# A change to a kernel

A Trainium2 kernel in Tile for eight cores. Each change is traced through the code before it is run; then its result is given, and at the end why.

## The inputs

From the reference program:

~~~python
kernel_name = 'mk_seq_postln_d1_jaxref_r4_67778f'
~~~

The reference program's inputs, by name, type and shape, before any split over the cores:

~~~text
L0_attn_x: bfloat16 [8, 512, 256]
L0_attn_Wqkv: bfloat16 [256, 768]
L0_attn_Wo: bfloat16 [256, 256]
L0_attn_bo: bfloat16 [256]
L0_ffn_ln1_w: bfloat16 [256]
L0_ffn_ln1_b: bfloat16 [256]
L0_ffn_w_qkv: bfloat16 [256, 768]
L0_ffn_w_proj: bfloat16 [256, 256]
L0_ffn_ln2_w: bfloat16 [256]
L0_ffn_ln2_b: bfloat16 [256]
L0_ffn_gate_w: bfloat16 [256, 8]
L0_ffn_gate_b: bfloat16 [8]
L0_ffn_w1: bfloat16 [8, 256, 1024]
L0_ffn_w2: bfloat16 [8, 1024, 256]
~~~

## The kernel

This version passes the check below.

~~~python
import math
import numpy as np
import concourse.bass as bass
from concourse import mybir
A = mybir.ActivationFunctionType
ALU = mybir.AluOpType
AX = mybir.AxisListType
BF = mybir.dt.bfloat16
FP = mybir.dt.float16
F32 = mybir.dt.float32
I32 = mybir.dt.int32
T, D, H, HD, E, HID = 512, 256, 16, 16, 8, 1024
NT = T // 128
CORES = ("core_a", "core_b", "hbm")
def input_shard_spec():
    return {"L0_attn_x": (CORES, None, None)}
def _tables():
    half = HD // 2
    inv = 1.0 / 10000.0 ** (np.arange(half, dtype=np.float32) / np.float32(half))
    tok = np.arange(T, dtype=np.float32).reshape(128, NT).T.reshape(-1)
    ang = tok[None, :] * inv[:, None]
    c, s = np.cos(ang), np.sin(ang)
    ct = np.concatenate([c, c], 0)
    st = np.concatenate([-s, s], 0)
    return np.concatenate([np.tile(ct, (8, 1)), np.tile(st, (8, 1))], 1).astype(np.float32)
def kernel(tc, ins, outs):
    nc = tc.nc
    p = np.arange(128)
    blk = (p[:, None] // 16 == p[None, :] // 16).astype(np.float32)
    tri = (p[:, None] < p[None, :]).astype(np.float32)
    eye = np.eye(128, dtype=np.float32)
    mask = np.stack([(p // 16) % 2 == 0, (p // 16) % 2 == 1], 1).astype(np.float32)
    rev = np.tile(E - np.arange(E, dtype=np.float32), (128, 1))
    pj = p[:, None] + 128.0 * np.arange(4)[None, :]
    rope_d = nc.inline_tensor(_tables().astype(mybir.dt.np(BF)), name="rope_d")
    mats_d = nc.inline_tensor(np.concatenate([eye, blk, tri], 1).astype(mybir.dt.np(BF)), name="mats_d")
    eyef_d = nc.inline_tensor(np.concatenate([eye, mask, rev, pj], 1).astype(np.float32), name="eyef_d")
    iota_d = nc.inline_tensor(np.concatenate([np.tile(1.0 + np.arange(T), (128, 1)), eye], 1).astype(np.float16), name="iota_d")
    EPS = 1e-5
    with tc.sbuf_pool(name="w", bufs=1) as wp, tc.sbuf_pool(name="a", bufs=1) as ap, tc.sbuf_pool(name="r", bufs=3) as rp:
        mats = wp.tile([128, 3, 128], BF, name="mats")
        nc.sync.dma_start(out=mats[:, 0:2], in_=mats_d[:, 0:256].rearrange("p (a b) -> p a b", a=2))
        x = wp.tile([128, NT, D], BF, name="x")
        xv = ins["L0_attn_x"][0].rearrange("(p t) d -> p t d", t=NT)
        nc.scalar.dma_start(out=x[:, 0:2], in_=xv[:, 0:2])
        wqkv = wp.tile([128, 2, 3 * D], BF, name="wqkv")
        wv = ins["L0_attn_Wqkv"][:, :].rearrange("(k p) n -> p k n", p=128)
        nc.sync.dma_start(out=wqkv[:, :, 0:512], in_=wv[:, :, 0:512])
        identb, blkones, trib = mats[:, 0, :], mats[:, 1, :], mats[:, 2, :]
        rope = wp.tile([128, 2, T], BF, name="rope")
        nc.scalar.dma_start(out=x[:, 2:4], in_=xv[:, 2:4])
        nc.sync.dma_start(out=rope[:], in_=rope_d[:].rearrange("p (a b) -> p a b", a=2))
        eyef = wp.tile([128, 142], F32, name="eyef")
        nc.scalar.dma_start(out=eyef[:], in_=eyef_d[:])
        identf, revc, pjc = eyef[:, 0:128], eyef[:, 130:138], eyef[:, 138:142]
        nc.sync.dma_start(out=wqkv[:, :, 512:768], in_=wv[:, :, 512:768])
        nc.sync.dma_start(out=mats[:, 2], in_=mats_d[:, 256:384])
        iotah = wp.tile([128, T + 128], FP, name="iotah")
        nc.sync.dma_start(out=iotah[:], in_=iota_d[:])
        iota, eyeh = iotah[:, 0:T], iotah[:, T:T + 128]
        wo = wp.tile([128, 2, D], BF, name="wo")
        nc.sync.dma_start(out=wo[:], in_=ins["L0_attn_Wo"][:, :].rearrange("(k p) n -> p k n", p=128))
        bo = wp.tile([1, D], BF, name="bo")
        nc.sync.dma_start(out=bo[:], in_=ins["L0_attn_bo"][:].rearrange("(o n) -> o n", o=1))
        lnrow = wp.tile([8, 128], BF, name="lnrow")
        for i, n in enumerate(("ln1_w", "ln1_b", "ln2_w", "ln2_b")):
            nc.sync.dma_start(out=lnrow[2 * i:2 * i + 2, :], in_=ins["L0_ffn_" + n][:].rearrange("(k p) -> k p", p=128))
        wqkv2 = wp.tile([128, 2, 3 * D], BF, name="wqkv2")
        nc.sync.dma_start(out=wqkv2[:], in_=ins["L0_ffn_w_qkv"][:, :].rearrange("(k p) n -> p k n", p=128))
        wpj = wp.tile([128, 2, D], BF, name="wpj")
        nc.sync.dma_start(out=wpj[:], in_=ins["L0_ffn_w_proj"][:, :].rearrange("(k p) n -> p k n", p=128))
        gw = wp.tile([128, 2, E], BF, name="gw")
        nc.sync.dma_start(out=gw[:], in_=ins["L0_ffn_gate_w"][:, :].rearrange("(k p) n -> p k n", p=128))
        gb = wp.tile([1, E], BF, name="gb")
        nc.sync.dma_start(out=gb[:], in_=ins["L0_ffn_gate_b"][:].rearrange("(o n) -> o n", o=1))
        w1 = wp.tile([128, E, 2, HID], BF, name="w1")
        w2 = wp.tile([128, E, 8, D], BF, name="w2")
        for e in range(E):
            nc.sync.dma_start(out=w1[:, e], in_=ins["L0_ffn_w1"][e].rearrange("(k p) h -> p k h", p=128))
            nc.sync.dma_start(out=w2[:, e], in_=ins["L0_ffn_w2"][e].rearrange("(k p) h -> p k h", p=128))
        nc.scalar.preload_act_table_set("natural_log_exp_and_others")
        eps = wp.tile([128, 1], F32, name="eps")
        nc.vector.memset(eps[:], 1e-6)
        mhalf = wp.tile([128, 4], F32, name="mhalf")
        nc.gpsimd.memset(mhalf[:], -0.5)
        onesr = wp.tile([1, 128], BF, name="onesr")
        nc.vector.memset(onesr[:], 1.0)
        onesb = wp.tile([128, 128], BF, name="onesb")
        nc.gpsimd.memset(onesb[:], 1.0)
        onesh = wp.tile([128, 128], FP, name="onesh")
        nc.gpsimd.memset(onesh[:], 1.0)
        onesf = wp.tile([128, 128], F32, name="onesf")
        nc.gpsimd.memset(onesf[:], 1.0)
        onesm = wp.tile([128, 128], F32, name="onesm")
        nc.gpsimd.memset(onesm[:], 1.0 / D)
        one8 = wp.tile([128, E], F32, name="one8")
        nc.gpsimd.memset(one8[:], 1.0)
        cz = wp.tile([128, E + 1], F32, name="cz")
        nc.gpsimd.memset(cz[:], 0.0)
        vaug1, vaug2 = [], []
        for h in range(2):
            v_ = wp.tile([128, 2, H, 17], BF, name=f"vaug1_{h}")
            nc.gpsimd.memset(v_[:, :, :, 16:17], 1.0)
            vaug1.append(v_)
        for h in range(2):
            v_ = wp.tile([128, 2, H, 17], FP, name=f"vaug2_{h}")
            nc.gpsimd.memset(v_[:, :, :, 16:17], 1.0)
            vaug2.append(v_)
        wsw = wp.tile([128, 2, 2, 16, 2, 8], BF, name="wsw")
        wv4 = wqkv[:, :, 0:512].rearrange("p k (s h c i) -> p k s h c i", s=2, c=2, i=8)
        def swap(m, eng):
            hs = slice(8 * m, 8 * m + 8)
            for k in range(2):
                for c in range(2):
                    eng.tensor_copy(wsw[:, k, :, hs, c, :], wv4[:, k, :, hs, 1 - c, :])
        swap(0, nc.vector)
        swap(1, nc.gpsimd)
        wsw2 = wsw[:].rearrange("p k s h c i -> p k (s h c i)")
        rsum = ap.tile([128, 2, NT, H], F32, name="rsum")
        QUADS = [(m, par) for m in range(2) for par in range(2)]
        at_cm = tc.sbuf_pool(name="at", bufs=1)
        atp = at_cm.__enter__()
        x1 = atp.tile([128, NT, D], F32, name="x1")
        x2 = ap.tile([128, NT, D], F32, name="x2")
        x3 = ap.tile([128, NT, D], F32, name="x3")
        z2h = [ap.tile([128, 2, D], FP, name=f"z2h{h}") for h in range(2)]
        lnc = ap.tile([128, 8], F32, name="lnc")
        hT = [atp.tile([128, 2, 256], FP, name=f"hT{h}") for h in range(2)]
        xT = [atp.tile([128, 2, 256], BF, name=f"xT{h}") for h in range(2)]
        O1 = [atp.tile([128, 2, D], BF, name=f"O1_{h}") for h in range(2)]
        O2 = [atp.tile([128, 2, D], FP, name=f"O2_{h}") for h in range(2)]
        KQ = [[atp.tile([128, 2, 256], BF, name=f"k1_{m}{h}") for h in range(2)] for m in range(2)]
        KT = [[KQ[m][h][:, 0] for h in range(2)] for m in range(2)]
        QT = [[[atp.tile([128, 256], BF, name=f"q1_{m}{c}{h}") for h in range(2)] for c in range(2)] for m in range(2)]
        KT2 = [[atp.tile([128, 256], FP, name=f"k2_{m}{h}") for h in range(2)] for m in range(2)]
        QT2 = [[[atp.tile([128, 256], FP, name=f"q2_{m}{c}{h}") for h in range(2)] for c in range(2)] for m in range(2)]
        x1g = ap.tile([128, NT, E], F32, name="x1g")
        gpp = ap.tile([128, 2, E], F32, name="gpp")
        cbt = ap.tile([128, E], F32, name="cbt")
        wg = ap.tile([128, 2, 2, E], FP, name="wg")
        ohb = ap.tile([128, NT, E], BF, name="ohb")
        ps_cm = tc.psum_pool(name="ps", bufs=3)
        psp = ps_cm.__enter__()
        pm_cm = tc.psum_pool(name="pm", bufs=1)
        pmp = pm_cm.__enter__()
        def misc(shape, dt=F32):
            return pmp.tile(shape, dt, tag="m", name="m", bufs=1)
        def one(tag, shape, dt=F32):
            return (psp if tag == "s" else pmp).tile(shape, dt, tag=tag, name=tag, **({} if tag == "s" else {"bufs": 1}))
        def scores(KT, QT, ai, m, par, qh, kp):
            ss = [psp.tile([128, 2, 2, 256], F32, tag="s", name="s") for _ in range(2)]
            for kk in range(2):
                for g in range(4):
                    r = slice(32 * g, 32 * g + 32)
                    nc.tensor.matmul(ss[g // 2][:, g % 2, kk, :], KT[m][kp][r, kk * 128:(kk + 1) * 128], QT[m][par][qh][r, :], start=True, stop=True)
            out = []
            for u in range(2):
                P = atp.tile([128, 2, 2, 256], BF, tag="P", name="P", bufs=20)
                nc.scalar.activation(P[:], ss[u][:], A.Exp, scale=0.25)
                out.append(P)
            return out
        def values(Ps, V, O, ai, m, par, qh):
            av = one("av", [128, 2, 4, 17])
            rec = rp.tile([128, 2, 4], F32, tag="rec", name="rec")
            Ov = O[qh][:].rearrange("p t (m g c i) -> p t m g c i", m=2, c=2, i=16)
            for tt in range(2):
                for g in range(4):
                    h = m * 8 + 2 * g + par
                    for kt in range(NT):
                        nc.tensor.matmul(av[:, tt, g, :], Ps[kt // 2][g // 2][:, g % 2, kt % 2, tt * 128:(tt + 1) * 128], V[kt // 2][:, kt % 2, h, :], start=(kt == 0), stop=(kt == NT - 1))
                if tt == 0:
                    yield
            nc.vector.reciprocal(rec[:], av[:, :, :, 16])
            for tt in range(2):
                nc.vector.tensor_tensor(Ov[:, tt, m, :, par, :], av[:, tt, :, 0:16], rec[:, tt, :].unsqueeze(2).to_broadcast([128, 4, 16]), ALU.mult)
            den = rsum[:, ai].rearrange("p t (m c g) -> p t m c g", m=2, c=2)[:, 2 * qh:2 * qh + 2, m, par, :]
            nc.vector.tensor_copy(den, av[:, :, :, 16])
            yield
        def rsqrt(outp, inp):
            nc.gpsimd.tensor_tensor(outp, inp, mhalf[:, 0:inp.shape[1]], ALU.pow)
        def stats(mv, src):
            st = rp.tile([128, 6], F32, tag="st", name="st")
            nc.vector.bn_stats(st[:], src)
            nc.vector.bn_aggr(mv, st[:])
        def norm(out, src, mv, r):
            nc.vector.tensor_scalar(out, src, mv, r, ALU.subtract, ALU.mult)
        def xtr(h, tag):
            m_ = one(tag, [128, 2, 2, 128], BF)
            for k in range(2):
                for t in range(2):
                    nc.tensor.transpose(m_[:, k, t, :], x[:, 2 * h + t, k * 128:(k + 1) * 128], identb)
            nc.vector.tensor_copy(xT[h][:].rearrange("p a b -> p (a b)"), m_[:].rearrange("p k a b -> p (k a b)"))
        def prep(m, h, ta, tb):
            pA, pB = one(ta, [128, 2, 256]), one(tb, [128, 2, 256])
            for ps, w_ in ((pA, wqkv), (pB, wsw2)):
                for s_ in range(2):
                    off = (1 - s_) * 256 + m * 128
                    for k in range(2):
                        nc.tensor.matmul(ps[:, s_, :], w_[:, k, off:off + 128], xT[h][:, k, :], start=(k == 0), stop=(k == 1))
                yield
            rc = [rope[:, i, h * 256:(h + 1) * 256].unsqueeze(1).to_broadcast([128, 2, 256]) for i in range(2)]
            sq = rp.tile([128, 2, 256], BF, tag="sq", name="sq")
            if m == 0:
                nc.scalar.activation(sq[:], pA[:], A.Square)
            tt = rp.tile([128, 2, 2, 256], BF, tag="tt", name="tt")
            nc.vector.tensor_tensor(tt[:, 1], pB[:], rc[1], ALU.mult)
            nc.vector.tensor_tensor(tt[:, 0], pA[:], rc[0], ALU.mult)
            q = rp.tile([128, 2, 256], BF, tag="q", name="q")
            nc.vector.tensor_tensor(q[:], tt[:, 0], tt[:, 1], ALU.add)
            if m == 1:
                nc.gpsimd.tensor_tensor(sq[:], q[:], q[:], ALU.mult)
            ms = misc([128, 2, 256])
            nc.tensor.matmul(ms[:].rearrange("p a b -> p (a b)"), blkones, sq[:].rearrange("p a b -> p (a b)"), start=True, stop=True)
            l = rp.tile([128, 2, 256], F32, tag="l", name="l")
            nc.scalar.activation(l[:], ms[:], A.Ln, bias=eps[:, 0:1])
            rr = rp.tile([128, 2, 256], BF, tag="rr", name="rr")
            nc.scalar.activation(rr[:], l[:], A.Exp, scale=-0.5)
            kq = KQ[m][h]
            nc.vector.tensor_tensor(kq[:], q[:], rr[:], ALU.mult)
            for par in range(2):
                nc.vector.tensor_scalar(QT[m][par][h][:], kq[:, 1], eyef[:, 128 + par:129 + par], None, ALU.mult)
            yield
        def vproj(h):
            mv_ = misc([128, 2, D])
            for t in range(2):
                for k in range(2):
                    nc.tensor.matmul(mv_[:, t, :], xT[h][:, k, t * 128:(t + 1) * 128], wqkv[:, k, 512:768], start=(k == 0), stop=(k == 1))
            nc.vector.tensor_copy(vaug1[h][:, :, :, 0:16], mv_[:].rearrange("p t (h i) -> p t h i", h=H))
        def gate_prep():
            m_ = misc([128, 8], BF)
            nc.tensor.transpose(m_[:], lnrow[:], mats[0:8, 0, 0:8])
            nc.vector.tensor_copy(lnc[:], m_[:])
            mt = misc([128, 2, 2, 128], BF)
            for k in range(2):
                for c in range(2):
                    nc.tensor.transpose(mt[:, c, k, :], wpj[:, k, c * 128:(c + 1) * 128], identb)
            wt = rp.tile([128, 2, 2, 128], F32, tag="wt", name="wt", bufs=1)
            nc.vector.tensor_copy(wt[:], mt[:])
            yield
            gp = rp.tile([128, 2, E], F32, tag="gp", name="gp", bufs=1)
            gq = rp.tile([128, 2, E], F32, tag="gq", name="gq", bufs=1)
            for k in range(2):
                nc.vector.tensor_scalar(gp[:, k, :], gw[:, k, :], lnc[:, 4 + k:5 + k], None, ALU.mult)
                nc.vector.tensor_scalar(gq[:, k, :], gw[:, k, :], lnc[:, 6 + k:7 + k], None, ALU.mult)
            mg = misc([128, 2, E])
            for k in range(2):
                nc.tensor.matmul(mg[:, 0, :], onesm[:], gp[:, k, :], start=(k == 0), stop=(k == 1))
            for k in range(2):
                nc.tensor.matmul(mg[:, 1, :], onesf[:], gq[:, k, :], start=(k == 0), stop=False)
            nc.tensor.matmul(mg[:, 1, :], onesr[:], gb[:], start=False, stop=True)
            nc.vector.tensor_copy(cbt[:], mg[:, 1, :])
            for k in range(2):
                nc.vector.tensor_tensor(gpp[:, k, :], gp[:, k, :], mg[:, 0, :], ALU.subtract)
            yield
            mw = misc([128, 2, E])
            for k in range(2):
                for c in range(2):
                    nc.tensor.matmul(mw[:, k, :], wt[:, c, k, :], gpp[:, c, :], start=(c == 0), stop=(c == 1))
            nc.vector.tensor_copy(wg[:, 0], mw[:])
            nc.vector.tensor_tensor(wg[:, 1], mw[:], wg[:, 0], ALU.subtract)
            yield
        def post1(qh):
            t0 = 2 * qh
            u = misc([128, 2, D])
            mo = one("av", [128, 2, 2, 128], BF)
            nc.tensor.matmul(u[:, 0, :], identb, x[:, t0, :], start=True, stop=False)
            nc.tensor.matmul(u[:, 0, :], onesr[:], bo[:], start=False, stop=False)
            yield
            for tt in range(2):
                for k in range(2):
                    nc.tensor.transpose(mo[:, k, tt, :], O1[qh][:, tt, k * 128:(k + 1) * 128], identb)
            oT = rp.tile([128, 2, 2, 128], BF, tag="oT", name="oT")
            nc.vector.tensor_copy(oT[:], mo[:])
            yield
            for tt in range(2):
                if tt:
                    nc.tensor.matmul(u[:, 1, :], identb, x[:, t0 + 1, :], start=True, stop=False)
                    nc.tensor.matmul(u[:, 1, :], onesr[:], bo[:], start=False, stop=False)
                for k in range(2):
                    nc.tensor.matmul(u[:, tt, :], oT[:, k, tt, :], wo[:, k, :], start=False, stop=(k == 1))
            mv = rp.tile([128, 2, 2], F32, tag="mv", name="mv")
            for tt in range(2):
                stats(mv[:, tt, :], u[:, tt, :])
            vv = rp.tile([128, 4], F32, tag="vv", name="vv")
            rs = rp.tile([128, 4], F32, tag="rs", name="rs")
            nc.gpsimd.tensor_scalar(vv[:, 0:2], mv[:, :, 1], 1.0 + EPS, EPS * EPS, ALU.mult, ALU.add)
            rsqrt(rs[:, 0:2], vv[:, 0:2])
            nc.gpsimd.tensor_scalar(vv[:, 2:4], mv[:, :, 1], EPS, None, ALU.add)
            rsqrt(rs[:, 2:4], vv[:, 2:4])
            z = rp.tile([128, 2, D], FP, tag="z", name="z")
            for tt in range(2):
                norm(z[:, tt, :], u[:, tt, :], mv[:, tt, 0:1], rs[:, tt:tt + 1])
            yield
            mz = one("av", [128, 2, 2, 128], FP)
            for tt in range(2):
                for k in range(2):
                    nc.tensor.transpose(mz[:, k, tt, :], z[:, tt, k * 128:(k + 1) * 128], eyeh)
            for k in range(2):
                nc.vector.tensor_scalar(hT[qh][:, k, :], mz[:, k].rearrange("p a b -> p (a b)"), lnc[:, k:k + 1], lnc[:, 2 + k:3 + k], ALU.mult, ALU.add)
            for tt in range(2):
                norm(x1[:, t0 + tt, :], u[:, tt, :], mv[:, tt, 0:1], rs[:, 2 + tt:3 + tt])
            yield
            for m in range(2):
                ps = one("av" if m == 0 else "m", [128, 2, 256])
                for s_ in range(2):
                    off = (1 - s_) * 256 + m * 128
                    for k in range(2):
                        nc.tensor.matmul(ps[:, s_, :], wqkv2[:, k, off:off + 128], hT[qh][:, k, :], start=(k == 0), stop=(k == 1))
                nc.vector.tensor_copy(KT2[m][qh][:], ps[:, 0, :])
                for par in range(2):
                    nc.vector.tensor_scalar(QT2[m][par][qh][:], ps[:, 1, :], eyef[:, 128 + par:129 + par], None, ALU.mult)
                yield
            mv_ = misc([128, 2, D])
            for tt in range(2):
                for k in range(2):
                    nc.tensor.matmul(mv_[:, tt, :], hT[qh][:, k, tt * 128:(tt + 1) * 128], wqkv2[:, k, 512:768], start=(k == 0), stop=(k == 1))
            nc.vector.tensor_copy(vaug2[qh][:, :, :, 0:16], mv_[:].rearrange("p t (h i) -> p t h i", h=H))
            yield
        def x1gate(qh):
            t0 = 2 * qh
            mx_ = misc([128, 2, 2, 128])
            for tt in range(2):
                for k in range(2):
                    nc.tensor.transpose(mx_[:, k, tt, :], x1[:, t0 + tt, k * 128:(k + 1) * 128], identf)
            xf = rp.tile([128, 2, 2, 128], F32, tag="xf", name="xf", bufs=1)
            nc.vector.tensor_copy(xf[:], mx_[:])
            yield
            ml = misc([128, 2, E])
            for tt in range(2):
                for k in range(2):
                    nc.tensor.matmul(ml[:, tt, :], xf[:, k, tt, :], gpp[:, k, :], start=(k == 0), stop=(k == 1))
            nc.vector.tensor_copy(x1g[:, t0:t0 + 2, :], ml[:])
            yield
        def post2(qh):
            t0 = 2 * qh
            mo = misc([128, 2, 2, 128], FP)
            for tt in range(2):
                for k in range(2):
                    nc.tensor.transpose(mo[:, k, tt, :], O2[qh][:, tt, k * 128:(k + 1) * 128], eyeh)
            oT = rp.tile([128, 2, 2, 128], FP, tag="oT2", name="oT2")
            nc.vector.tensor_copy(oT[:], mo[:])
            yield
            u = misc([128, 2, D])
            for tt in range(2):
                for k in range(2):
                    nc.tensor.matmul(u[:, tt, :], oT[:, k, tt, :], wpj[:, k, :], start=(k == 0), stop=(k == 1))
            lp = one("av", [128, 2, E])
            for tt in range(2):
                for i, (k, c) in enumerate(((0, 0), (1, 0), (0, 1), (1, 1))):
                    nc.tensor.matmul(lp[:, tt, :], oT[:, k, tt, :], wg[:, c, k, :], start=(i == 0), stop=(i == 3))
            mv = rp.tile([128, 2, 2], F32, tag="mv", name="mv")
            for tt in range(2):
                nc.vector.tensor_tensor(x2[:, t0 + tt, :], u[:, tt, :], x1[:, t0 + tt, :], ALU.add)
                stats(mv[:, tt, :], x2[:, t0 + tt, :])
            vv = rp.tile([128, 4], F32, tag="vv", name="vv")
            nc.gpsimd.tensor_scalar(vv[:, 0:2], mv[:, :, 1], EPS, None, ALU.add)
            rs = rp.tile([128, 4], F32, tag="rs", name="rs")
            rsqrt(rs[:, 0:2], vv[:, 0:2])
            l1 = rp.tile([128, 2, E], F32, tag="l1", name="l1")
            nc.vector.tensor_tensor(l1[:], lp[:], x1g[:, t0:t0 + 2, :], ALU.add)
            lg = rp.tile([128, 2, E], F32, tag="lg", name="lg")
            for tt in range(2):
                nc.vector.scalar_tensor_tensor(lg[:, tt, :], l1[:, tt, :], rs[:, tt:tt + 1], cbt[:], ALU.mult, ALU.add)
            mx = rp.tile([128, 2], F32, tag="mx", name="mx")
            nc.vector.tensor_reduce(mx[:], lg[:], AX.X, ALU.max)
            oh = rp.tile([128, 2, E], F32, tag="oh", name="oh")
            for tt in range(2):
                nc.vector.scalar_tensor_tensor(oh[:, tt, :], lg[:, tt, :], mx[:, tt:tt + 1], revc, ALU.is_ge, ALU.mult)
            mi = rp.tile([128, 2], F32, tag="mi", name="mi")
            nc.vector.tensor_reduce(mi[:], oh[:], AX.X, ALU.max)
            nc.vector.tensor_tensor(ohb[:, t0:t0 + 2, :], revc.unsqueeze(1).to_broadcast([128, 2, E]), mi[:].unsqueeze(2).to_broadcast([128, 2, E]), ALU.is_equal)
            nc.gpsimd.tensor_tensor(x3[:, t0:t0 + 2, :], x2[:, t0:t0 + 2, :], x1[:, t0:t0 + 2, :], ALU.add)
            for tt in range(2):
                norm(z2h[qh][:, tt, :], x2[:, t0 + tt, :], mv[:, tt, 0:1], rs[:, tt:tt + 1])
            yield
        ET = mybir.EngineType
        ms_cm = tc.manual_schedule(engines={ET.PE})
        ms_cm.__enter__()
        Ps = {}
        U = [(0, m, par, qh) for qh in range(2) for m, par in QUADS] + [(1, m, par, qh) for qh in range(2) for m, par in QUADS]
        order = [(0, 0), (1, 0), (0, 1), (1, 1), (2, 0), (3, 0), (2, 1), (3, 1)]
        order += [(u, k) for u in range(4, 8) for k in range(2)]
        order += [(u, 0) for u in range(8, 12)] + [(u, 1) for u in range(8, 12)]
        order += [(u, k) for u in range(12, 16) for k in range(2)]
        def pair(n):
            u, kp = order[n]
            ai, m, par, qh = U[u]
            Ps.setdefault(u, []).append(scores((KT, KT2)[ai], (QT, QT2)[ai], ai, m, par, qh, kp))
        AVG = {}
        def av(u):
            if u not in AVG:
                ai, m, par, qh = U[u]
                AVG[u] = values(Ps[u], (vaug1, vaug2)[ai], (O1, O2)[ai], ai, m, par, qh)
            return AVG[u]
        def step(g, n=1):
            for _ in range(n):
                next(g, None)
        xtr(0, "m")
        p00, p01 = prep(0, 0, "s", "s"), prep(0, 1, "s", "av")
        step(p00, 2)
        xtr(1, "av")
        step(p00)
        step(p01, 3)
        p10, p11, gp = prep(1, 0, "m", "av"), prep(1, 1, "m", "av"), gate_prep()
        c0, c1 = post1(0), post1(1)
        g0, g1, d0, d1 = x1gate(0), x1gate(1), post2(0), post2(1)
        fill = {
            0: [(p10, 2)], 1: [(p10, 1)], 2: [(p11, 2)], 3: [(p11, 1)],
            4: [vproj], 5: [vproj, (gp, 1)], 6: [0, 0], 7: [1, 1, (gp, 1)],
            8: [2, 2, 3, 3], 9: [(c0, 2)], 10: [(c0, 1)], 11: [4, 4],
            12: [(c0, 1)], 13: [5, 5, (c0, 1)], 14: [(c0, 1), (gp, 1)], 15: [6, 6, (c1, 1)],
            16: [7, 7], 17: [(c1, 1)], 18: [(c1, 1)], 19: [(c0, 1), (c1, 2)],
            20: [(c1, 1)], 21: [(c1, 1)], 22: [8, 8, (g0, 1)], 23: [9, 9, (g0, 1)],
            24: [10, 10, 11, 11], 25: [(g1, 1)], 26: [(d0, 1), (g1, 1)], 27: [12, 12], 28: [(d0, 1)], 29: [13, 13],
            30: [], 31: [14, 14, 15, 15, (d1, 2)],
        }
        vh = [0, 1]
        for n in range(32):
            pair(n)
            for f in fill[n]:
                if f is vproj:
                    vproj(vh.pop(0))
                elif isinstance(f, int):
                    step(av(f))
                else:
                    step(*f)
        mc = misc([128, NT + 1, E])
        nc.tensor.matmul(mc[:, 0, :], trib, ohb[:, 0, :], start=True, stop=True)
        nc.tensor.matmul(mc[:, 1:5, :], onesb[:], ohb[:, 0:1, :].to_broadcast([128, 4, E]), start=True, stop=False)
        nc.tensor.matmul(mc[:, 2:5, :], onesb[:], ohb[:, 1:2, :].to_broadcast([128, 3, E]), start=False, stop=False)
        nc.tensor.matmul(mc[:, 1, :], trib, ohb[:, 1, :], start=False, stop=False)
        nc.tensor.matmul(mc[:, 3:5, :], onesb[:], ohb[:, 2:3, :].to_broadcast([128, 2, E]), start=False, stop=False)
        nc.tensor.matmul(mc[:, 4, :], onesb[:], ohb[:, 3, :], start=False, stop=False)
        nc.tensor.matmul(mc[:, 2, :], trib, ohb[:, 2, :], start=False, stop=False)
        nc.tensor.matmul(mc[:, 3, :], trib, ohb[:, 3, :], start=False, stop=True)
        ms_cm.__exit__(None, None, None)
        cnt = ap.tile([1, E], I32, name="cnt")
        nc.vector.tensor_scalar(cnt[:], mc[0:1, NT, :], 1.0, None, ALU.max)
        posE = ap.tile([128, NT, E], F32, name="posE")
        nc.vector.scalar_tensor_tensor(posE[:], mc[:, 0:NT, :], 1.0, ohb[:], ALU.add, ALU.mult)
        nc.vector.tensor_copy(cz[:, 1:E + 1], mc[:, NT, :])
        pm_cm.__exit__(None, None, None)
        ps_cm.__exit__(None, None, None)
        at_cm.__exit__(None, None, None)
        mo_cm = tc.sbuf_pool(name="mo", bufs=1)
        mop = mo_cm.__enter__()
        def counts(eng, et):
            return nc.values_load_multi_w_load_instructions(cnt[0:1, :], engines=[et], min_val=1, max_val=T)[1]
        def shapes(eng, vals, dims, o=0):
            rs_ = [eng.shape_register(o + i) for i in range(E)]
            for i in range(0, E, 4):
                eng.move_shape(rs_[i:i + 4], [dims(v) for v in vals[i:i + 4]])
            return rs_
        srP = shapes(nc.tensor, counts(nc.tensor, ET.PE), lambda v: [(1, v)])
        srA = shapes(nc.scalar, counts(nc.scalar, ET.Activation), lambda v: [(1, v), (T, 2)])
        cv = counts(nc.vector, ET.DVE)
        srV = shapes(nc.vector, cv, lambda v: [(1, v)])
        ys = mop.tile([128, 2, 2 * T], BF, name="ys")
        yts = [mop.tile([128, 2, T], BF, name=f"yt{i}") for i in range(2)]
        for i in range(2):
            nc.gpsimd.memset(yts[i][:], 0.0)
        obs = [mop.tile([128, 2, D], BF, name=f"ob{h}") for h in range(2)]
        PT = mop.tile([128, NT, T], BF, name="PT")
        p2_cm = tc.psum_pool(name="p2", bufs=1)
        pp = p2_cm.__enter__()
        er_cm = tc.sbuf_pool(name="er", bufs=2)
        er = er_cm.__enter__()
        hbs, xss, Pes = {}, {}, {}
        def onehot(e):
            Pe = er.tile([128, NT, T], BF, tag="Pe", name="Pe", bufs=3)
            for t in range(NT):
                nc.vector.tensor_scalar(Pe[:, t, :].shape_from_register(srV[e]), iota.shape_from_register(srV[e]), posE[:, t, e:e + 1], None, ALU.is_equal)
            Pes[e] = Pe
        def dispatch(e):
            xs = er.tile([128, 2, T], BF, tag="xs", name="xs")
            for k in range(2):
                xp = pp.tile([128, T], F32, tag="xp", name="xp", bufs=2)
                for t in range(NT):
                    nc.tensor.matmul(xp[:].shape_from_register(srP[e]), z2h[t // 2][:, t % 2, k * 128:(k + 1) * 128], Pes[e][:, t, :].shape_from_register(srP[e]), start=(t == 0), stop=(t == NT - 1))
                nc.vector.tensor_scalar(xs[:, k, :].shape_from_register(srV[e]), xp[:].shape_from_register(srV[e]), lnc[:, 4 + k:5 + k], lnc[:, 6 + k:7 + k], ALU.mult, ALU.add)
            xss[e] = xs
        def up(e):
            hb = er.tile([128, 8, T], BF, tag="hb", name="hb")
            for mp in range(4):
                hp = pp.tile([128, 2, T], F32, tag="hp", name="hp", bufs=2)
                for mi_ in range(2):
                    mt = 2 * mp + mi_
                    for k in range(2):
                        nc.tensor.matmul(hp[:, mi_, :].shape_from_register(srP[e]), w1[:, e, k, mt * 128:(mt + 1) * 128], xss[e][:, k, :].shape_from_register(srP[e]), start=(k == 0), stop=(k == 1))
                nc.scalar.activation(hb[:, 2 * mp:2 * mp + 2, :].shape_from_register(srA[e]), hp[:].shape_from_register(srA[e]), A.Gelu_apprx_tanh)
            hbs[e] = hb
        def down(e):
            for d in range(2):
                yp = pp.tile([128, T], F32, tag="yp", name="yp", bufs=2)
                for kh in range(8):
                    nc.tensor.matmul(yp[:].shape_from_register(srP[e]), w2[:, e, kh, d * 128:(d + 1) * 128], hbs[e][:, kh, :].shape_from_register(srP[e]), start=(kh == 0), stop=(kh == 7))
                nc.vector.tensor_copy(yts[e % 2][:, d, :].shape_from_register(srV[e]), yp[:].shape_from_register(srV[e]))
            nc.vector.tensor_copy(ys[:, :, bass.ds(bases[e], T)], yts[e % 2][:])
        onehot(0)
        dispatch(0)
        onehot(1)
        up(0)
        dispatch(1)
        onehot(2)
        base = ap.tile([128, E], F32, name="base")
        nc.vector.tensor_tensor_scan(base[:], one8[:], cz[:, 0:E], 0.0, ALU.mult, ALU.add)
        basei = ap.tile([1, E], I32, name="basei")
        nc.vector.tensor_copy(basei[:], base[0:1, :])
        bm1 = ap.tile([128, E], F32, name="bm1")
        nc.vector.tensor_scalar(bm1[:], base[:], -1.0, None, ALU.add)
        bases = nc.values_load_multi_w_load_instructions(basei[0:1, :], engines=[ET.DVE], min_val=0, max_val=T)[1]
        up(1)
        down(0)
        dispatch(2)
        onehot(3)
        sl8 = mop.tile([128, NT, E], F32, name="sl8")
        nc.vector.tensor_tensor(sl8[:], posE[:], bm1[:].unsqueeze(1).to_broadcast([128, NT, E]), ALU.add)
        nc.vector.tensor_tensor(sl8[:], sl8[:], ohb[:], ALU.mult)
        slot = mop.tile([128, NT], F32, name="slot")
        nc.vector.tensor_reduce(slot[:], sl8[:], AX.X, ALU.add)
        dg = mop.tile([128, NT, 128], FP, name="dg")
        for t in range(NT):
            nc.vector.tensor_scalar(dg[:, t, :], eyeh, slot[:, t:t + 1], None, ALU.mult)
        mb = pp.tile([128, T], F32, tag="xp", name="xp", bufs=2)
        nc.tensor.matmul(mb[:], onesh[:], dg[:].rearrange("p a b -> p (a b)"), start=True, stop=True)
        slb = mop.tile([128, T], FP, name="slb")
        nc.vector.tensor_copy(slb[:], mb[:])
        for j in range(NT):
            nc.vector.tensor_scalar(PT[:, j, :], slb[:], pjc[:, j:j + 1], None, ALU.is_equal)
        for e in range(2, E):
            up(e)
            if e + 1 < E:
                dispatch(e + 1)
                if e + 2 < E:
                    onehot(e + 2)
            down(e - 1)
        down(E - 1)
        er_cm.__exit__(None, None, None)
        p2_cm.__exit__(None, None, None)
        p3_cm = tc.psum_pool(name="p3", bufs=2)
        pp = p3_cm.__enter__()
        ev = [mop.tile([128, 8, 2 * D], BF, name=f"ev{h}") for h in range(2)]
        yy = [mop.tile([128, D], BF, name=f"yy{j}") for j in range(NT)]
        for j in range(NT):
            y = pp.tile([128, 2, 128], BF, tag="c", name="c")
            for d in range(2):
                nc.tensor.transpose(y[:, d, :], ys[:, d, j * 128:(j + 1) * 128], identb)
            nc.vector.tensor_copy(yy[j][:], y[:].rearrange("p a b -> p (a b)"))
        def combine(hf):
            c = pp.tile([128, 2, D], F32, tag="cc", name="cc")
            for tt in range(2):
                t = hf * 2 + tt
                for j in range(NT):
                    nc.tensor.matmul(c[:, tt, :], PT[:, j, t * 128:(t + 1) * 128], yy[j][:], start=(j == 0), stop=(j == NT - 1))
            u = rp.tile([128, 2, D], F32, tag="uf", name="uf", bufs=2)
            nc.vector.tensor_tensor(u[:], c[:], x3[:, 2 * hf:2 * hf + 2, :], ALU.add)
            mv = rp.tile([128, 2, 2], F32, tag="mv", name="mv")
            for tt in range(2):
                stats(mv[:, tt, :], u[:, tt, :])
            vv = rp.tile([128, 4], F32, tag="vv", name="vv")
            nc.gpsimd.tensor_scalar(vv[:, 0:2], mv[:, :, 1], EPS, None, ALU.add)
            rs = rp.tile([128, 4], F32, tag="rs", name="rs")
            rsqrt(rs[:, 0:2], vv[:, 0:2])
            for tt in range(2):
                norm(obs[hf][:, tt, :], u[:, tt, :], mv[:, tt, 0:1], rs[:, tt:tt + 1])
        ov = outs[0].rearrange("r (p t) d -> p r (t d)", t=NT)
        G8 = [list(range(8))]
        with tc.collective(replica_groups=G8, shared_outs=[ev[0][:], ev[1][:]], sems=2) as cc:
            incs = []
            for hf in range(2):
                combine(hf)
                incs.append(cc.remote_dma_broadcast_einops(ev[hf][:], obs[hf][:].rearrange("p t d -> p (t d)"), remote_sem=cc.sems[hf], repeat="R p f -> S p R f"))
            for hf in range(2):
                cc.wait_inc(cc.sems[hf], 16, acquire=[ev[hf][:]])
        for hf in range(2):
            for g in range(4):
                (nc.sync if g % 2 else nc.scalar).dma_start(out=ov[:, 2 * g:2 * g + 2, 512 * hf:512 * hf + 512], in_=ev[hf][:, 2 * g:2 * g + 2, :])
        p3_cm.__exit__(None, None, None)
        mo_cm.__exit__(None, None, None)
~~~

## The check

Each version is built for the chip and then run in the instruction-level simulator with its race detector on. The run must end, and the outputs must be finite and agree with the reference within bounds. A version can fail by a data race, a semaphore race, a deadlock, NaN or inf, wrong values, a read of memory that it has not written, or a refusal by the build. The simulator fills memory that was never written with NaN and refuses most reads of bytes that still belong to an earlier tile. Tile gives a tile its slot at its first write; tiles of one tag take their slots in the order in which the code first writes them, while other ready work may be reordered; a deadlock over slots is found when the kernel is built.

## Change 1, to the kernel above

~~~diff
--- before.py
+++ after.py
@@ -60,8 +60,8 @@
         iota, eyeh = iotah[:, 0:T], iotah[:, T:T + 128]
         wo = wp.tile([128, 2, D], BF, name="wo")
         nc.sync.dma_start(out=wo[:], in_=ins["L0_attn_Wo"][:, :].rearrange("(k p) n -> p k n", p=128))
-        bo = wp.tile([1, D], BF, name="bo")
-        nc.sync.dma_start(out=bo[:], in_=ins["L0_attn_bo"][:].rearrange("(o n) -> o n", o=1))
+        bo = wp.tile([128, D], BF, name="bo")
+        nc.sync.dma_start(out=bo[:], in_=ins["L0_attn_bo"][:].rearrange("(o n) -> o n", o=1).to_broadcast([128, D]))
         lnrow = wp.tile([8, 128], BF, name="lnrow")
         for i, n in enumerate(("ln1_w", "ln1_b", "ln2_w", "ln2_b")):
             nc.sync.dma_start(out=lnrow[2 * i:2 * i + 2, :], in_=ins["L0_ffn_" + n][:].rearrange("(k p) -> k p", p=128))
@@ -113,8 +113,10 @@
             for k in range(2):
                 for c in range(2):
                     eng.tensor_copy(wsw[:, k, :, hs, c, :], wv4[:, k, :, hs, 1 - c, :])
+        xb = wp.tile([128, NT, D], FP, name="xb")
         swap(0, nc.vector)
         swap(1, nc.gpsimd)
+        nc.gpsimd.tensor_tensor(xb[:], x[:], bo[:].unsqueeze(1).to_broadcast([128, NT, D]), ALU.add)
         wsw2 = wsw[:].rearrange("p k s h c i -> p k (s h c i)")
         rsum = ap.tile([128, 2, NT, H], F32, name="rsum")
         QUADS = [(m, par) for m in range(2) for par in range(2)]
@@ -245,6 +247,7 @@
             mg = misc([128, 2, E])
             for k in range(2):
                 nc.tensor.matmul(mg[:, 0, :], onesm[:], gp[:, k, :], start=(k == 0), stop=(k == 1))
+            yield
             for k in range(2):
                 nc.tensor.matmul(mg[:, 1, :], onesf[:], gq[:, k, :], start=(k == 0), stop=False)
             nc.tensor.matmul(mg[:, 1, :], onesr[:], gb[:], start=False, stop=True)
@@ -256,16 +259,24 @@
             for k in range(2):
                 for c in range(2):
                     nc.tensor.matmul(mw[:, k, :], wt[:, c, k, :], gpp[:, c, :], start=(c == 0), stop=(c == 1))
+                if k == 0:
+                    yield
             nc.vector.tensor_copy(wg[:, 0], mw[:])
             nc.vector.tensor_tensor(wg[:, 1], mw[:], wg[:, 0], ALU.subtract)
             yield
+        def vproj2(qh, tag):
+            mv_ = one(tag, [128, 2, D])
+            for tt in range(2):
+                for k in range(2):
+                    nc.tensor.matmul(mv_[:, tt, :], hT[qh][:, k, tt * 128:(tt + 1) * 128], wqkv2[:, k, 512:768], start=(k == 0), stop=(k == 1))
+            nc.vector.tensor_copy(vaug2[qh][:, :, :, 0:16], mv_[:].rearrange("p t (h i) -> p t h i", h=H))
         def post1(qh):
             t0 = 2 * qh
+            ta = "m" if qh == 0 else "av"
             u = misc([128, 2, D])
+            nc.tensor.matmul(u[:].rearrange("p a b -> p (a b)"), eyeh, xb[:, t0:t0 + 2, :].rearrange("p a b -> p (a b)"), start=True, stop=False)
+            yield
             mo = one("av", [128, 2, 2, 128], BF)
-            nc.tensor.matmul(u[:, 0, :], identb, x[:, t0, :], start=True, stop=False)
-            nc.tensor.matmul(u[:, 0, :], onesr[:], bo[:], start=False, stop=False)
-            yield
             for tt in range(2):
                 for k in range(2):
                     nc.tensor.transpose(mo[:, k, tt, :], O1[qh][:, tt, k * 128:(k + 1) * 128], identb)
@@ -273,11 +284,8 @@
             nc.vector.tensor_copy(oT[:], mo[:])
             yield
             for tt in range(2):
-                if tt:
-                    nc.tensor.matmul(u[:, 1, :], identb, x[:, t0 + 1, :], start=True, stop=False)
-                    nc.tensor.matmul(u[:, 1, :], onesr[:], bo[:], start=False, stop=False)
-                for k in range(2):
-                    nc.tensor.matmul(u[:, tt, :], oT[:, k, tt, :], wo[:, k, :], start=False, stop=(k == 1))
+                for k in range(2):
+                    nc.tensor.matmul(u[:, tt, :], oT[:, k, tt, :], wo[:, k, :], start=False, stop=(tt == 1 and k == 1))
             mv = rp.tile([128, 2, 2], F32, tag="mv", name="mv")
             for tt in range(2):
                 stats(mv[:, tt, :], u[:, tt, :])
@@ -290,18 +298,18 @@
             z = rp.tile([128, 2, D], FP, tag="z", name="z")
             for tt in range(2):
                 norm(z[:, tt, :], u[:, tt, :], mv[:, tt, 0:1], rs[:, tt:tt + 1])
-            yield
-            mz = one("av", [128, 2, 2, 128], FP)
+            for tt in range(2):
+                norm(x1[:, t0 + tt, :], u[:, tt, :], mv[:, tt, 0:1], rs[:, 2 + tt:3 + tt])
+            yield
+            mz = one(ta, [128, 2, 2, 128], FP)
             for tt in range(2):
                 for k in range(2):
                     nc.tensor.transpose(mz[:, k, tt, :], z[:, tt, k * 128:(k + 1) * 128], eyeh)
             for k in range(2):
                 nc.vector.tensor_scalar(hT[qh][:, k, :], mz[:, k].rearrange("p a b -> p (a b)"), lnc[:, k:k + 1], lnc[:, 2 + k:3 + k], ALU.mult, ALU.add)
-            for tt in range(2):
-                norm(x1[:, t0 + tt, :], u[:, tt, :], mv[:, tt, 0:1], rs[:, 2 + tt:3 + tt])
             yield
             for m in range(2):
-                ps = one("av" if m == 0 else "m", [128, 2, 256])
+                ps = one("m" if m == 0 else ta, [128, 2, 256])
                 for s_ in range(2):
                     off = (1 - s_) * 256 + m * 128
                     for k in range(2):
@@ -310,18 +318,17 @@
                 for par in range(2):
                     nc.vector.tensor_scalar(QT2[m][par][qh][:], ps[:, 1, :], eyef[:, 128 + par:129 + par], None, ALU.mult)
                 yield
-            mv_ = misc([128, 2, D])
-            for tt in range(2):
-                for k in range(2):
-                    nc.tensor.matmul(mv_[:, tt, :], hT[qh][:, k, tt * 128:(tt + 1) * 128], wqkv2[:, k, 512:768], start=(k == 0), stop=(k == 1))
-            nc.vector.tensor_copy(vaug2[qh][:, :, :, 0:16], mv_[:].rearrange("p t (h i) -> p t h i", h=H))
-            yield
+            if qh == 1:
+                vproj2(1, "m")
+                yield
         def x1gate(qh):
             t0 = 2 * qh
             mx_ = misc([128, 2, 2, 128])
             for tt in range(2):
                 for k in range(2):
                     nc.tensor.transpose(mx_[:, k, tt, :], x1[:, t0 + tt, k * 128:(k + 1) * 128], identf)
+                if tt == 0:
+                    yield
             xf = rp.tile([128, 2, 2, 128], F32, tag="xf", name="xf", bufs=1)
             nc.vector.tensor_copy(xf[:], mx_[:])
             yield
@@ -329,6 +336,8 @@
             for tt in range(2):
                 for k in range(2):
                     nc.tensor.matmul(ml[:, tt, :], xf[:, k, tt, :], gpp[:, k, :], start=(k == 0), stop=(k == 1))
+                if tt == 0:
+                    yield
             nc.vector.tensor_copy(x1g[:, t0:t0 + 2, :], ml[:])
             yield
         def post2(qh):
@@ -405,14 +414,14 @@
         c0, c1 = post1(0), post1(1)
         g0, g1, d0, d1 = x1gate(0), x1gate(1), post2(0), post2(1)
         fill = {
-            0: [(p10, 2)], 1: [(p10, 1)], 2: [(p11, 2)], 3: [(p11, 1)],
-            4: [vproj], 5: [vproj, (gp, 1)], 6: [0, 0], 7: [1, 1, (gp, 1)],
-            8: [2, 2, 3, 3], 9: [(c0, 2)], 10: [(c0, 1)], 11: [4, 4],
-            12: [(c0, 1)], 13: [5, 5, (c0, 1)], 14: [(c0, 1), (gp, 1)], 15: [6, 6, (c1, 1)],
-            16: [7, 7], 17: [(c1, 1)], 18: [(c1, 1)], 19: [(c0, 1), (c1, 2)],
-            20: [(c1, 1)], 21: [(c1, 1)], 22: [8, 8, (g0, 1)], 23: [9, 9, (g0, 1)],
-            24: [10, 10, 11, 11], 25: [(g1, 1)], 26: [(d0, 1), (g1, 1)], 27: [12, 12], 28: [(d0, 1)], 29: [13, 13],
-            30: [], 31: [14, 14, 15, 15, (d1, 2)],
+            0: [(p10, 1)], 1: [(p10, 1)], 2: [(p10, 1), (p11, 1)], 3: [(p11, 1)],
+            4: [(p11, 1), vproj], 5: [vproj, (gp, 1)], 6: [0, 0, (gp, 1)], 7: [1, 1, (gp, 1)],
+            8: [2, 2, (gp, 1)], 9: [3, 3, (gp, 1)], 10: [(c0, 2)], 11: [(c0, 1)],
+            12: [4, 4], 13: [5, 5, (c0, 1)], 14: [(c0, 1), 6], 15: [(c0, 1), 6],
+            16: [(c1, 1), 7, 7], 17: [(c1, 1)], 18: [(c1, 1), "v0"], 19: [(c1, 2)],
+            20: [(c1, 1)], 21: [(c1, 1), (g0, 1)], 22: [8, 8, (g0, 1)], 23: [9, 9, (g0, 1)],
+            24: [10, 10, (g0, 1)], 25: [11, 11, (d0, 1)], 26: [(d0, 1)], 27: [12, 12, (g1, 1)], 28: [(g1, 1)], 29: [13, 13, (g1, 1)],
+            30: [(g1, 1)], 31: [14, 14, 15, 15, (d1, 2)],
         }
         vh = [0, 1]
         for n in range(32):
@@ -420,6 +429,8 @@
             for f in fill[n]:
                 if f is vproj:
                     vproj(vh.pop(0))
+                elif f == "v0":
+                    vproj2(0, "av")
                 elif isinstance(f, int):
                     step(av(f))
                 else:
~~~

### Trace

1. The diff in order.
- `bo` becomes [128, D], filled by one broadcast DMA.
- A new `xb` (FP, [128, NT, D], pool `w`) is written on `nc.gpsimd` from `x` and `bo`.
- `gate_prep` gets two extra yields, inside `mg` and inside `mw` (tag m).
- `vproj2(qh, tag)` takes the second value projection out of `post1`.
- `post1` seeds `u` with one matmul of `eyeh` by `xb`. `mo` is requested after the yield, the x1 norms move up a stage, and `mz` and `ps` change tags.
- `x1gate` gets two extra yields (tag m).
- `fill` is rewritten, and the loop gains `"v0"`.

2. `bo` and `xb`. The DRAM source [1, 256] is repeated over 128 partitions; the Trainium skill's DMA page says a source may repeat. The only matmuls reading the old `bo` row are the removed ones, and `gb` keeps `onesr`. The add has bf16 SBUF inputs and an fp16 SBUF output, so GpSimd touches no PSUM. Both `x` halves and `bo` are written by DMAs traced earlier, and Tile derives those waits. The add waits on no PE work, so stalling it cannot close a cycle.

3. Space. `bo` already reserved 512 bytes on every partition, so growth is `xb`: 4*256*2 = 2048 bytes. In bytes with 32-byte padding:
- Pool w: 89632 + 2048 = 91680.
- Pool a: 11392.
- Pool r: 40288 (`tt` 6144, `l` 6144, `uf` 4096, `sq`, `q`, `rr`, `oT`, `z`, `oT2` 3072 each, `wt` and `xf` 2048 each, the rest 1216).
- Pool at: 67584, of which P is 20*2048 = 40960.

The attention phase totals 210944. In the later phase mo is 34976 and er 32768, giving 211104. The usable size is about 208 KiB = 212992. Both fit, with about 1,700 bytes left at the tightest.

4. Does the merged seed of `u` break accumulation? `u` is 512 fp32 = one bank. The seed has N = 512, K = 128, fp16 on both sides, start=True, and sets every column. The four `oT` x `wo` matmuls use start=False and add onto set bits. No other start=True hits this bank while `u` lives, since `mo` is in the av bank. The old second start for `u[:, 1, :]` came after the first half's seed had accumulated nothing further with start; it is now gone. `stats` follows all of them in program order. fp16 x+bo is finer than bf16, so values hold.

5. Do the new yields in `mg`, `mw`, `mx_` and `ml` let another group interfere? Each half completes its accumulation before the other half's start=True clears bits, and clearing leaves data. What remains is whether another m tile is first written on PE while one is half built, because PE keeps program order and m has one slot. That would deadlock.

6. Tag m, first trips:
- Fill 0: p10's pA.
- Fill 1: pB in av.
- Fill 2: `ms` after pA is read, then p11's pA.
- Fill 3: pB in av.
- Fill 4: `ms`, then `vproj`.
- Fill 5: `vproj`, then `m_` and `mt`.
- Fill 6: `mg` half 0. Fill 7: `mg` half 1 and `gpp`.
- Fill 8: `mw` k=0. Fill 9: `mw` k=1 and `wg`.

Units 0 to 3 between them use only av. No m tile intrudes.

7. Middle trips:
- Fill 10: `u` in m, `mo` in av. Fill 11: `u` finished, and z and x1 normed, so `u`'s last readers are emitted.
- Fill 12: unit 4 in av, after the copy of `mo`.
- Fill 13: unit 5, then `mz` in m; it waits only on the norms, which wait on the finished PE work.
- Fill 14: `ps` m=0 in m, then half of unit 6 in av. Fill 15: `ps` m=1 in m (ta is "m" for qh=0), so the live av tile is not disturbed; then unit 6's second half.
- Fill 16: c1's `u` in m, unit 7 in av. Fill 17: `mo` in av, with O1[1] complete.
- Fill 18: `u` ends, then v0 in av. Fill 19: `mz` in av, `ps` m=0 in m. Fill 20: `ps` m=1 in av.
- Fill 21: `vproj2(1, "m")`, then `mx_` tt=0 in m.

Each request finds the former tile's last PE access already behind it.

8. Last trips: 22 ends `mx_`; 23 and 24 hold `ml`; meanwhile units 8 to 10 use av only. At 25 `post2` `mo` takes m; at 26 `u` takes m and `lp` av. From 27 to 30 g1 runs its four stages while 12 and 13 use av. At 31 units 14 and 15, then d1's two stages, then `mc`. The four steps each of g0 and g1, five of `gp`, six of c0 and seven of c1 match the yields.

9. Are inputs written before the moved readers?
- Pair 4 reads KT[1][0], finished at fill 2. Pair 6 reads KT[1][1], finished at fill 4.
- Pairs 16 to 19 read KT2[m][0], written at 14 and 15. Pair 20 reads KT2[0][1], from 19. Pair 22 reads KT2[1][1], from 20.
- Unit 8 at 22 reads vaug2[0] (18) and vaug2[1] (21).
- `post2(0)` at 26 reads x1g from 24; `post2(1)` reads x1g from 30. `gpp` dates from 7, `lnc` from 5.

10. Could the later `values` starve P? With three s slots, pair n needs about 2n-1 P tiles allocated. At n = 22 that is 43, less 32 freed by units 0 to 7, leaving 11. At n = 12 it is 23-16 = 7. All are below 20. `xf` has one slot: g0's is last read at 24, g1's written at 28. `z`, `mv` and `rs` have three slots, with every reader emitted before reuse.

11. Dispatch: `f == "v0"` against tuples and ints is False, and `f is vproj` is tested first, so every entry reaches its branch.

12. The forecast is a pass. The riskiest new access is `mz` in tag m at fill 13 while `u` held that slot; it is closed because `u`'s last PE access is already behind it, and `u`'s last readers, the norms, wait only on the finished PE work. The residual doubt is the space margin under 2 KiB and the DRAM broadcast form.

Verdict before the run: it passes the check (chance of passing: 88 in 100).

### Result

The version passed the check.

## Why change 1 passed

A near version deadlocked:

~~~text
concourse.bass_interp.DeadlockException: Deadlock detected!
Tile m_1376 (needed by I-1377, InstMatmult from kernel.py::348) is waiting for a slot of tag 'm' (without tag= or offset=, a tile's tag is its name) of pool 'pm' (bufs=1); all of that tag's slots are held by m_1359.
If the tiles on a line above must be live at the same time, raise bufs= for their tag or give some of them another tag.
Core 0, ins I-1378, InstMatmult from kernel.py::348 deadlocked waiting for instruction I-1377, InstMatmult from kernel.py::348 to start in instruction I-1378
[cut]
~~~

From that version to this one:

~~~diff
--- before.py
+++ after.py
@@ -421,6 +421,6 @@
             16: [(c1, 1), 7, 7], 17: [(c1, 1)], 18: [(c1, 1), "v0"], 19: [(c1, 2)],
             20: [(c1, 1)], 21: [(c1, 1), (g0, 1)], 22: [8, 8, (g0, 1)], 23: [9, 9, (g0, 1)],
-            24: [10, 10, (g0, 1)], 25: [11, 11, (g1, 1)], 26: [(d0, 1), (g1, 1)], 27: [(d0, 1)], 28: [12, 12, (g1, 1)], 29: [13, 13, (g1, 1)],
-            30: [], 31: [14, 14, 15, 15, (d1, 2)],
+            24: [10, 10, (g0, 1)], 25: [11, 11, (d0, 1)], 26: [(d0, 1)], 27: [12, 12, (g1, 1)], 28: [(g1, 1)], 29: [13, 13, (g1, 1)],
+            30: [(g1, 1)], 31: [14, 14, 15, 15, (d1, 2)],
         }
         vh = [0, 1]
~~~

The place most easily broken is `x1gate`. Its new `if tt == 0:` / `yield` leaves `mx_` half built across fill entries. `mx_`, like `post2`'s `mo` and `u`, comes from `misc`: tag `m`, `bufs=1`. Under `manual_schedule` PE keeps the written order, so a new `m` tile written between the two halves waits for a slot whose release needs transposes queued behind it.

The near version did this. Entry 25 had `(g1, 1)`, the first half of `mx_`. Entry 26 had `(d0, 1), (g1, 1)`, so `post2`'s `mo` was written before the second half. The message gives the rule: `m_1376` waits for tag `m` of pool `pm` (bufs=1), held by `m_1359`. The message does not name the variables, but by the hunk headers line 348 is the transpose into `post2`'s `mo`, so `m_1376` is that `mo`; the `m` tile first written just before it is g1's `mx_`. It is the only place in those lines where an `m` tile comes between halves.

The passing line puts `(d0, 1)` at 25 and 26, so `mo` and `u` are finished first, then g1's four steps at 27, 28, 29 and 30. Units 12 and 13, the only value units there, use `av`. d1 starts at 31, after g1's last step wrote `x1g`. The starting kernel also had `26: [(d0, 1), (g1, 1)]`; there `mx_` and its copy `xf` were finished in one step, which protected it.

On a chip. No chip run of this version is shown, and a pass in the simulator leaves that open.

The trace in hindsight. The forecast was right. Step 5 stated the deciding rule: a half-built tile, one slot, PE in program order. Step 8 closed the place where the near version broke: "From 27 to 30 g1 runs its four stages while 12 and 13 use av", with d0 already done at 25 and 26. Step 12 named `mz` as riskiest instead; its closing is sound, but the near version's failure was at `mx_`.

Step 3 is false in one figure: "the rest 1216" should be 1376. Its pool total of 40288 is right, as are 210944 and 211104.

The pass settles both open doubts: the space fits and the DRAM broadcast of `bo` builds.

To carry over. When a yield splits the building of a tile whose tag has one slot, and PE order is fixed by hand, list every fill entry between the two halves and check that none first writes another tile of that tag.
